# A change to a kernel

A Trainium2 kernel in raw Bass. Each change is traced through the code before it is run; then its result is given, and at the end why.

## The inputs

From the reference program:

~~~python
kernel_name = 'mk_adj_resnorm_d1_adj_128_269211'
_drawn_inputs = setup_inputs
def setup_inputs(seed: int = 0):
    np.random.seed(seed)
    _w = jnp.asarray
    def _rec_inputs():
        import jax
        import jax.numpy as jnp
        _gk = jax.random.key(seed)
        x = -9.806e-05 + 1 * jax.random.normal(jax.random.fold_in(_gk, 1), (8192, 128), jnp.float32)
        _a = jax.random.bernoulli(jax.random.fold_in(_gk, 2), 0.00390625, (8192, 8192))
        _a = jnp.logical_or(_a, jnp.eye(8192, dtype=bool))
        _af = _a.astype(jnp.float32)
        _af = _af * jax.random.uniform(jax.random.fold_in(_gk, 3), (8192, 8192), jnp.float32, 0.05, 1)
        adj = _af
        return x, adj
    x, adj = _rec_inputs()
    def _L0_gnn_setup():
        import jax, jax.numpy as jnp
        import numpy as np
        def _lap_mul(A, x):
            d = 1.0 / jnp.sqrt(jnp.sum(A, axis=-1))
            return d[:, None] * (A @ (d[:, None] * x))
        key = jax.random.key(seed)
        k1, k2, k3, k4, k5, k6 = jax.random.split(key, 6)
        N, D_IN, D_OUT = (4096, 128, 128)
        x = jax.random.normal(k1, (N, D_IN), dtype=jnp.float32)
        A = jax.random.uniform(k2, (N, N), dtype=jnp.float32)
        s1 = 1.0 / np.sqrt(D_IN)
        W1 = jax.random.uniform(k3, (D_IN, D_OUT), minval=-s1, maxval=s1, dtype=jnp.float32)
        b1 = jax.random.uniform(k4, (D_OUT,), minval=-s1, maxval=s1, dtype=jnp.float32)
        W2 = jax.random.uniform(k5, (D_IN, D_OUT), minval=-s1, maxval=s1, dtype=jnp.float32)
        b2 = jax.random.uniform(k6, (D_OUT,), minval=-s1, maxval=s1, dtype=jnp.float32)
        return {'x': x, 'A': A, 'W1': W1, 'b1': b1, 'W2': W2, 'b2': b2, 'sigma': 1, 'k': 4}
    _L0_gnn_all = _L0_gnn_setup()
    _L0_gnn_in = {k: v for k, v in _L0_gnn_all.items() if k in ('W1', 'b1', 'W2', 'b2', )}
    del _L0_gnn_all
    return {
        "x": x,
        "adj": adj,
        "L0_gnn_W1": _L0_gnn_in["W1"],
        "L0_gnn_b1": _L0_gnn_in["b1"],
        "L0_gnn_W2": _L0_gnn_in["W2"],
        "L0_gnn_b2": _L0_gnn_in["b2"],
    }
def setup_inputs(seed=0):
    import zlib
    import numpy as np
    out = dict(_drawn_inputs(seed))
    spreads = {}
    factors = {}
    for name, (base, spread) in spreads.items():
        noise = np.random.default_rng([zlib.crc32(name.encode()), seed]).standard_normal(out[name].shape)
        drawn = base * np.exp(spread * noise) if base else spread * noise
        out[name] = jnp.asarray(drawn.astype(out[name].dtype))
    for name, factor in factors.items():
        out[name] = (out[name] * factor).astype(out[name].dtype)
    return out
~~~

## The kernel

This version passes the check below. Parts that the changes do not touch are left out, as marked.

~~~python
import numpy as np
import concourse.bass as bass
from concourse import mybir
from contextlib import ExitStack
F32 = mybir.dt.float32
F32R = mybir.dt.float32r
U32 = mybir.dt.uint32
ALU = mybir.AluOpType
ACT = mybir.ActivationFunctionType
AX = mybir.AxisListType.X
N, D, P = 8192, 128, 128
T = N // P
BC = 512
B = N // BC
TB = BC // P
KNN, TOP = 4, 8
# ... lines 17 to 23 stand in the diff
SLOTS_A, SLOTS_B = 14, 4
SLOTS_2 = 6
# ... lines 26 to 31 stand in the diff
PIECES = GT // PT
RAW, SPLIT = 3, 2
LN_EPS, D2_EPS, SLOPE = 1e-5, 1e-10, 0.1
C_ID, C_WIN = 0, P
# ... lines 36 to 50 left out
def plan_ab():
# ... lines 52 to 62 left out
    for b in range(B):
        on_arrival = [q for q in loads[b] if q < b]
        ahead = sum(q < b - 1 for q in loads[b][:AHEAD + 1])
        late = [] if b == 0 else [(b - 1, b - 1)] + [(r, b - 1) for r in reversed(held(b - 1))]
        products.append([(b, q) for q in on_arrival[:ahead]] + late + [(b, q) for q in on_arrival[ahead:]])
# ... lines 68 to 77 stand in the diff
    closed = {b: max(prod_at[bq] for bq in flat if bq[0] == b) for b in range(B)}
    def left(n):
        b, q = one[n]
# ... lines 81 to 95 left out
    with ctx:
        top_of = {"next": -(-nc.sbuf_base // 64) * 64}
        def sb(name, shape, dt=F32, at=None):
            if at is None:
                at = top_of["next"]
                top_of["next"] += -(-int(np.prod(shape[1:])) * 4 // 64) * 64
            top_of[name] = at
            return nc.alloc_sbuf_tensor_at(name, shape, dt, offset=at)
        def sem(name):
            return ctx.enter_context(nc.semaphore(name))
        R1 = sb("R1", [P, 2 * N])
        R2 = sb("R2", [P, N])
        ring = sb("ring", [P, SLOTS_B, TB, BC])
        zh = sb("zh", [P, N], F32R)
        zl = sb("zl", [P, N], F32R)
        sqn = sb("sqn", [P, 2, BC], F32R)
        sel = sb("sel", [P, SQH, P], F32R)
        zst = sb("zst", [P, 2, 2, P], F32R)
        ident = sb("ident", [P, P])
        w1 = sb("w1", [P, D])
        w2 = sb("w2", [P, D])
        b1r = sb("b1r", [P, D])
        b2r = sb("b2r", [P, D])
# ... lines 119 to 123 left out
        d2s = sb("d2s", [P, T])
        sval_t = sb("sval_t", [P, T * KNN])
        tiny = sb("tiny", [P, 5, GT])
# ... lines 127 to 147 left out
        xgh = sb("xgh", [P, GT, D], F32R, at=over + 2 * SPLIT * PIECE * 4)
        acc = R2[:, 0:HB * BC]
# ... lines 150 to 153 left out
        xg = cut(GT * D).rearrange("p (j d) -> p j d", j=GT)
        flush = cut(BC)
        top = cut(GT * TOP).rearrange("p (j m) -> p j m", j=GT)
        place = cut(GT * TOP).bitcast(U32).rearrange("p (j m) -> p j m", j=GT)
        dist = cut(GT * KNN).rearrange("p (j m) -> p j m", j=GT)
        near = cut(GT * KNN).rearrange("p (j m) -> p j m", j=GT)
        sval = sval_t[:, :].rearrange("p (t m) -> p t m", t=T)
# ... lines 161 to 184 stand in the diff
        PS = ctx.enter_context(nc.psum_tensor("PS", [P, 8, BC], F32))
        gate = sem("gate")
        s_const = sem("s_const")
# ... lines 188 to 209 left out
        dve3 = sem("dve3")
        dve4 = sem("dve4")
        act1 = sem("act1")
        st_ok = sem("st_ok")
        gram = sem("gram")
        copied = sem("copied")
        placed = sem("placed")
        dist_ok = sem("dist_ok")
        near_ok = sem("near_ok")
        act3 = sem("act3")
        r2_ok = sem("r2_ok")
        root2_ok = sem("root2_ok")
# ... lines 222 to 254 stand in the diff
                self.eng, self.own, self.base, self.n = eng, own, base, 0
            def __call__(self, ins):
                self.n += 1
                ins.then_inc(self.own, 1)
                self.eng.wait_ge(self.own, self.base + self.n)
        def hold(eng):
            eng.sem_inc(gate, 1)
        def bcast(ap, n):
            return ap.unsqueeze(len(ap.shape)).to_broadcast(list(ap.shape) + [n])
        def newton(link, r, root, y0, a, y1):
            link(nc.vector.reciprocal(y0, root))
            link(nc.vector.tensor_tensor(a, y0, y0, ALU.mult))
            link(nc.vector.tensor_tensor(a, a, r, ALU.mult))
            link(nc.vector.tensor_scalar(a, a, -0.5, 1.5, ALU.mult, ALU.add))
            link(nc.vector.tensor_tensor(y1, y0, a, ALU.mult))
        blocks2 = list(reversed(range(B)))
        last_quad = {}
# ... lines 272 to 282 stand in the diff
        for k in range(late):
            at_k = (2 * k + 1) * NE // late
            turn[at_k // NE][at_k % NE].append((2, early + k))
        for k in range(early):
            at_k = 2 * NE + ((k + 1) * (GT - 2) * NE - 1) // early
            turn[at_k // NE][at_k % NE].append((1, k))
        @block.sync
        def _(sp):
            sp.dma_start(ident[:, :], consts[:, C_ID:C_ID + P]).then_inc(s_const, 16)
            sp.dma_start(e_raw, consts[:, C_E:C_E + SQH * P]).then_inc(s_const, 16)
            sp.dma_start(window, consts[:, C_WIN:C_WIN + WIN]).then_inc(s_const, 16)
            sp.dma_start(masks[:, :], consts[:, C_MASK:C_MASK + 2]).then_inc(s_const, 16)
            sp.dma_start(w1[:, :], W1).then_inc(s_const, 16)
            sp.dma_start(w2[:, :], W2).then_inc(s_const, 16)
            sp.dma_start(b1r[:, :], b1.partition_broadcast(P)).then_inc(s_const, 16)
            sp.dma_start(b2r[:, :], b2.partition_broadcast(P)).then_inc(s_const, 16)
            for n, (b, q) in enumerate(one + two):
                m = before_of[n]
                if m is not None and m >= n_one:
                    sp.wait_ge(prod2, m - n_one + 1)
                elif m is not None:
                    sp.wait_ge(rows_added, (B - 1) * (m // B) + max(m % B, 1))
                    if one[m] in prod_at:
                        sp.wait_ge(prod1, prod_at[one[m]])
                sp.dma_start(slots_a[slot_of[n]], at[b, q]).then_inc(ld_a[slot_of[n]], 16)
                if n == 1:
                    sp.dma_start(xs, x.rearrange("(t p) d -> p t d", p=P)).then_inc(s_x, 16)
            sp.wait_ge(prod2, len(two))
            sp.wait_ge(y_ok, B)
            sp.dma_start(xg, x[0:GT * P].rearrange("(t p) d -> p t d", p=P)).then_inc(s_xn, 16)
            def group_loads(g, first):
                for k in range(NP):
                    ib, p = k // PIECES, k % PIECES
                    if not first or k >= RAW:
                        sp.wait_ge(rest, g * NP + (k - RAW + 1))
                    half = p % (TB // PT) * PT
                    src = at[ib, bass.ds(g * (GT // TB) + p // (TB // PT), 1), :, half:half + PT, :]
                    sp.dma_start(raw[k % RAW], src.rearrange("o p k c -> p (o k) c")).then_inc(ld_b[k % RAW], 16)
                    if k == RAW - 1:
# ... lines 322 to 349 stand in the diff
            started = [0] * B
            def product(b, q):
                n = load_at[b, q]
                first = started[b] == 0
# ... lines 354 to 424 left out
            def scores(g, j, c, first):
# ... lines 426 to 430 left out
                for h in range(2):
                    cc = 2 * c + h
                    bank = PS[:, 2 * (c % 2) + h]
                    cols = slice(cc * BC, (cc + 1) * BC)
# ... lines 435 to 439 left out
            def piece(g, k):
                ib, p, s = k // PIECES, k % PIECES, k % SPLIT
                bank = PS[:, 4 + ib % 3]
                if p == 0:
                    if not (isinstance(g, int) and g == 0 and ib < 3):
                        pe.wait_ge(flushed, HB * g + ib - 2)
                    if ib == 0:
                        pe.wait_ge(xg_ok, g + 1)
                pe.wait_ge(rounded, NP * g + k + 1)
                for kk in range(PT):
                    t = p * PT + kk
                    pe.matmul(bank, xgh[:, t], ah[:, s, kk], start=p == 0 and kk == 0, stop=False)
                    pe.matmul(bank, xgl[:, t], ah[:, s, kk], start=False, stop=False)
                pe.wait_ge(rest, NP * g + k + 1)
                for kk in range(PT):
                    i = pe.matmul(bank, xgh[:, p * PT + kk], al[:, s, kk], start=False,
                                  stop=p == PIECES - 1 and kk == PT - 1)
                i.then_inc(prodb, 1)
            def group_pe(g):
                for j in range(GT):
                    for c in range(NE):
                        scores(g, j, c, isinstance(g, int) and g == 0)
                        for back, k in turn[j][c]:
                            if not isinstance(g, int) or g >= back:
                                piece(g - back, k)
            pe.wait_ge(sqn_ok, 1)
            for g in (0, 1, 2):
                group_pe(g)
            with pe.Fori(3, G) as g:
# ... lines 469 to 527 stand in the diff
            for b in range(B):
                act.wait_ge(sums_read, b + 1)
                act.activation(tiny[:, 0, 0:TB], rowsum[:, b * TB:(b + 1) * TB], ACT.Sqrt).then_inc(root_ok, 1)
# ... lines 531 to 555 left out
            def s_of_distances(g):
                act.wait_ge(dist_ok, g + 1)
                act.activation(dist, dist, ACT.Sqrt).then_inc(act3, 1)
                act.wait_ge(act3, g + 1)
                act.activation(near, dist, ACT.Exp, scale=-0.5).then_inc(near_ok, 1)
            def root_of_sums(g):
                act.wait_ge(r2_ok, g + 1)
                act.activation(tiny[:, 1], tiny[:, 0], ACT.Sqrt).then_inc(root2_ok, 1)
            def round_piece(g, k):
                turns = (NP // RAW) * g + k // RAW + 1
                n, k = NP * g + k, k % NP
                act.wait_ge(ld_b[k % RAW], 16 * turns)
                if not (isinstance(g, int) and n < SPLIT):
                    act.wait_ge(prodb, n - SPLIT + 1)
                act.activation(ah[:, k % SPLIT], raw[k % RAW], ACT.Copy).then_inc(rounded, 1)
            def flush_unit(g, ib):
                act.wait_ge(prodb, PIECES * (HB * g + ib + 1))
                if not (isinstance(g, int) and g == 0 and ib == 0):
                    act.wait_ge(added, HB * g + ib)
                act.activation(flush, PS[:, 4 + ib % 3], ACT.Copy).then_inc(flushed, 1)
            def group_act(g):
                first = isinstance(g, int) and g == 0
                for j in range(GT):
                    for c in range(NE):
# ... lines 580 to 584 left out
                        act.wait_ge(gram, NE * (GT * g + j) + c + 1)
                        act.activation(score[j % 2][:, c * EC:(c + 1) * EC],
                                       PS[:, 2 * (c % 2):2 * (c % 2) + 2].rearrange("p b c -> p (b c)"),
                                       ACT.Copy).then_inc(copied, 1)
# ... lines 589 to 598 left out
            round_piece(0, 0)
            for g in (1, 2):
                group_act(g)
# ... lines 602 to 642 stand in the diff
                if not (first and j < 2):
                    pool.wait_ge(gram, NE * (GT * g + j - 1))
                    hold(pool)
                t = (GT * g + j) * P
                pool.tensor_copy(zst[:, j % 2, 0], zh[:, bass.ds(t, P)]).then_inc(st_ok, 1)
                pool.tensor_copy(zst[:, j % 2, 1], zl[:, bass.ds(t, P)]).then_inc(st_ok, 1)
            def add_unit(g, ib):
                pool.wait_ge(flushed, HB * g + ib + 1)
                cols = acc[:, ib * BC:(ib + 1) * BC]
                pool.tensor_tensor(cols, cols, flush, ALU.add).then_inc(added, 1)
            def rest_of_piece(g, k):
                n, k = NP * g + k, k % NP
                pool.wait_ge(rounded, n + 1)
                pool.tensor_tensor(al[:, k % SPLIT], raw[k % RAW], ah[:, k % SPLIT].bitcast(F32), ALU.subtract)\
                    .then_inc(rest, 1)
            def group_pool(g):
                first = isinstance(g, int) and g == 0
# ... lines 660 to 675 left out
            rest_of_piece(0, 0)
            for g in (1, 2):
                group_pool(g)
            with pool.Fori(3, G - 1) as g:
# ... lines 680 to 714 stand in the diff
            v.memset(ones[:, :], 1.0).then_inc(dve, 1)
            link.n += 1
            v.wait_ge(s_const, 16 * 8)
            link(v.tensor_copy(sel[:, :, :].rearrange("p k m -> p (k m)"), e_raw))
            v.sem_inc(const_ok, 1)
# ... lines 720 to 730 left out
            def add_tiles(b):
                v.wait_ge(rows_added, (B - 1) * (b + 1))
                link(v.tensor_tensor(half, total[:, 0:2 * BC], total[:, 2 * BC:4 * BC], ALU.add))
                v.tensor_tensor(part, half[:, 0:BC], half[:, BC:2 * BC], ALU.add).then_inc(part_ok, 1)
# ... lines 735 to 737 left out
            def scale_xs(b):
                cols = slice(b * TB, (b + 1) * TB)
# ... lines 740 to 753 left out
            def make_y(pi):
# ... lines 755 to 758 left out
                cols = R2[:, b * BC:(b + 1) * BC]
# ... lines 760 to 776 left out
            def make_zl(pi):
                b = blocks2[pi]
                cols = slice(b * BC, (b + 1) * BC)
# ... lines 780 to 790 left out
            for h in range(2):
                hi = tmp[:, h * BC:(h + 1) * BC]
# ... lines 793 to 798 left out
            def base3(g):
                return K3 * g - (0 if is_first(g) else CHA + CHB)
            def find(g, j):
                before = 0 if is_first(g) else CHA if j == 0 else CHA + CHB
                v.wait_ge(copied, NE * (GT * g + j + 1))
                hold(v)
                v.max(top[:, j], score[j % 2]).then_inc(dve3, 1)
                v.wait_ge(dve3, base3(g) + before + j + 1)
                hold(v)
                v.max_index(place[:, j], top[:, j], score[j % 2]).then_inc(placed, 1)
            def chain_a(g):
                lk = Link(v, dve3, base3(g + 1))
                v.wait_ge(placed, GT * (g + 1))
# ... lines 812 to 814 left out
                v.tensor_scalar(dist, dist, 0.0, D2_EPS, ALU.max, ALU.add).then_inc(dist_ok, 1)
                hold(v)
                v.tensor_copy(sidx[:, bass.ds(g * GT, GT)], place[:, :, 0:KNN]).then_inc(idx_ok, 1)
                v.wait_ge(idx_ok, g + 1)
# ... lines 819 to 843 stand in the diff
                find(g, 0)
                if not is_first(g):
                    chain_b(g - 1, 1)
                for j in range(1, GT):
                    find(g, j)
# ... lines 849 to 931 stand in the diff
    adj = np.asarray(adj)
    at = np.ascontiguousarray(adj.reshape(B, BC, T // TB, TB, P).transpose(0, 2, 4, 3, 1))
    arrays = {
        "x": np.ascontiguousarray(x), "at": at,
        "W1": np.ascontiguousarray(L0_gnn_W1), "b1": np.ascontiguousarray(L0_gnn_b1),
        "W2": np.ascontiguousarray(L0_gnn_W2), "b2": np.ascontiguousarray(L0_gnn_b2),
        "consts": constants(),
    }
    nc = bacc.Bacc("TRN2", target_bir_lowering=False, num_devices=1)
# ... lines 941 to 946 stand in the diff
~~~

## The check

Each version is built for the chip and then run in the instruction-level simulator with its race detector on. The run must end, and the outputs must be finite and agree with the reference within bounds. A version can fail by a data race, a semaphore race, a deadlock, NaN or inf, wrong values, a read of memory that it has not written, or a refusal by the build. The simulator fills memory that was never written with NaN and refuses most reads of bytes that still belong to an earlier tile. The race detector takes semaphore waits and drains, with what follows from them, as order. Queue order serves between TensorE's matmuls and transposes, except in the row-tile case below; on another engine it does not order a compute instruction's write after an earlier compute instruction's read, whatever the distance. It also counts as data races, when nothing orders them, two engines on one PSUM bank and 32-partition quadrant, reads included; two matmuls from different row tiles of one tiling mode into one bank and quadrant; and two Pool instructions in which different Q7 cores both read or both write the same 16 partitions, the cores being counted from each operand's start partition. A wait on an engine's compute instruction covers its earlier compute instructions. Most reads of SBUF or PSUM bytes last written under another tensor's name are refused, padding included.

## Change 1, to the kernel above

~~~diff
--- before.py
+++ after.py
@@ -17,7 +17,6 @@
 GT = 8
 G = T // GT
 HB = 9
-HEAVY, LIGHT = 0, 1
 EC = 2 * BC
 NE = N // EC
 SQH = B // 2
@@ -26,6 +25,12 @@
 YB = 7
 DEFER = (0, 1, 2, 2, 3, 3, 3, 2, 2, 1, 0, 0, 0, 0, 0, 0)
 AHEAD = 3
+RAW_T = 4
+BY_POOL = 2
+LIGHTS, HEAVIES = range(HB), range(HB, B)
+LAST = (G - 1) * GT // TB
+FIN = (0, 1, 2, 9, 3, 10, 4, 11, 5, 12, 6, 7, 13, 8, 14, 15)
+FIN_AT = (27, 33, 39, 46, 52, 58, 65, 71, 77, 84, 90, 96, 103, 109, 116, 129)
 SLOT = TB * BC
 PT = 2
 PIECE = PT * BC
@@ -68,10 +73,17 @@
     products.append([(B - 1, B - 1)] + [(r, B - 1) for r in held(B - 1)])
     two = [(b, q) for b in reversed(range(B)) for q in range(b + 1, B) if b not in held(q)]
     return loads, products, two
-def build(nc, x, at, W1, b1, W2, b2, consts, out, xs_dram):
+def plan_tail():
+    quads = [(HB, h) for h in range(LAST)]
+    quads += [(b, h) for b in LIGHTS for h in range(LAST, B)]
+    quads += [(HB, h) for h in range(LAST, B)]
+    quads += [(b, h) for b in HEAVIES[1:] for h in range(B)]
+    return quads
+def build(nc, x, at, W1, b1, W2, b2, consts, out, xs_dram, xh_dram, xl_dram):
     loads, products, two = plan_ab()
     one = [(b, q) for b in range(B) for q in loads[b]]
     n_one = len(one)
+    tail = plan_tail()
     load_at = {bq: n for n, bq in enumerate(one)}
     flat = [bq for part_ in products for bq in part_]
     prod_at = {bq: n + 1 for n, bq in enumerate(flat)}
@@ -161,24 +173,27 @@
         sidx = cut(T * KNN).bitcast(U32).rearrange("p (t m) -> p t m", t=T)
         assert at_[0] + GT * D <= N
         xgl = sb("xgl", [P, GT, D], F32R, at=top_of["R2"] + 4 * at_[0])
-        xsc = R1[:, 0:N].rearrange("p (t d) -> p t d", d=D)
+        xsh = sb("xsh", [P, T, D], F32R, at=top_of["zh"])
+        xsl = sb("xsl", [P, T, D], F32R, at=top_of["zl"])
+        raw_t = [R1[:, k * SLOT:(k + 1) * SLOT].rearrange("p (k c) -> p k c", c=BC) for k in range(RAW_T - 1)]
+        raw_t.append(sb("raw_last", [P, TB, BC], at=top_of["sqn"])[:, :, :])
+        ah_t = [sb(f"ah_t{k}", [P, TB, BC], F32R, at=top_of["ring"] + k * SLOT * 4) for k in range(2)]
+        al_t = [sb("al_t0", [P, TB, BC], F32R, at=top_of["ring"] + 2 * SLOT * 4),
+                sb("al_t1", [P, TB, BC], F32R, at=top_of["R1"] + (RAW_T - 1) * SLOT * 4)]
         bt = [N]
         def cut1(n):
             bt[0] += n
             return R1[:, bt[0] - n:bt[0]]
-        gx = [cut1(TB * KNN * D).rearrange("p (j m d) -> p (j m) d", j=TB, m=KNN) for _ in range(2)]
+        gx = [cut1(TB * KNN * D).rearrange("p (j m d) -> p j m d", j=TB, m=KNN) for _ in range(2)]
         gs = [cut1(BC).rearrange("p (j d) -> p j d", j=TB) for _ in range(2)]
         yf = [cut1(BC) for _ in range(2)]
         xb = [cut1(BC).rearrange("p (j d) -> p j d", j=TB) for _ in range(2)]
         res = [cut1(BC).rearrange("p (j d) -> p j d", j=TB) for _ in range(2)]
-        small = sb("small", [P, 2 * TB * (2 * KNN + 1 + 6 + 2 + 1)])
+        small = sb("small", [P, 2 * TB * (6 + 2 + 1)])
         ct = [0]
         def cut2(n):
             ct[0] += n
             return small[:, ct[0] - n:ct[0]]
-        gidx = [cut2(TB * KNN).bitcast(U32) for _ in range(2)]
-        gval = [cut2(TB * KNN) for _ in range(2)]
-        gd2 = [cut2(TB) for _ in range(2)]
         stats = [cut2(TB * 6).rearrange("p (j s) -> p j s", j=TB) for _ in range(2)]
         mv = [cut2(TB * 2).rearrange("p (j s) -> p j s", j=TB) for _ in range(2)]
         rstd = [cut2(TB) for _ in range(2)]
@@ -222,33 +237,36 @@
         s_xn = sem("s_xn")
         xg_ok = sem("xg_ok")
         s_xg = sem("s_xg")
+        s_xg_last = sem("s_xg_last")
         acc0 = sem("acc0")
         ld_b = [sem(f"ld_b{s}") for s in range(RAW)]
         prodb = sem("prodb")
         flushed = sem("flushed")
         added = sem("added")
-        s_xsc = sem("s_xsc")
-        ld_c = [sem(f"ld_c{s}") for s in range(SLOTS_B)]
-        prod4 = sem("prod4")
+        s_split = sem("s_split")
+        s_xs = [sem(f"s_xs{k}") for k in range(3)]
+        ld_t = [sem(f"ld_t{k}") for k in range(RAW_T)]
         rounded = sem("rounded")
         rest = sem("rest")
         idx_ok = sem("idx_ok")
         xgh_ok = sem("xgh_ok")
-        def pair(name):
-            return [sem(f"{name}_{k}") for k in ("heavy", "light")]
-        dve4, fin = pair("dve4"), pair("fin")
-        gi_ok = pair("gi_ok")
-        s_gx = pair("s_gx")
-        wt_ok = pair("wt_ok")
-        gs_ok = pair("gs_ok")
-        u_ok = pair("u_ok")
-        yf_ok = pair("yf_ok")
-        v_ok = pair("v_ok")
-        s_xb = pair("s_xb")
-        var_ok = pair("var_ok")
-        std_ok = pair("std_ok")
-        out_ok = pair("out_ok")
-        s_out = pair("s_out")
+        rnd_t = sem("rnd_t")
+        al_pool = sem("al_pool")
+        al_dve = sem("al_dve")
+        prod_t = sem("prod_t")
+        light_ok = sem("light_ok")
+        s_gx = [sem(f"s_gx{k}") for k in range(2)]
+        wt_ok = sem("wt_ok")
+        gs_ok = sem("gs_ok")
+        u_ok = sem("u_ok")
+        yf_light = sem("yf_light")
+        yf_heavy = sem("yf_heavy")
+        v_ok = sem("v_ok")
+        s_xb = [sem(f"s_xb{k}") for k in range(2)]
+        var_ok = sem("var_ok")
+        std_ok = sem("std_ok")
+        out_ok = sem("out_ok")
+        s_out = [sem(f"s_out{k}") for k in range(2)]
         block = ctx.enter_context(nc.Block())
         class Link:
             def __init__(self, eng, own, base):
@@ -272,11 +290,20 @@
         for n, (b, q) in enumerate(two):
             last_quad[b] = n + 1
         CHA, CHB = 2, 9
-        TWO = HB - (B - HB)
         def is_first(n):
             return isinstance(n, int) and n == 0
-        def lights(s):
-            return [2 * s, 2 * s + 1] if isinstance(s, int) and s < TWO else [s + TWO]
+        n_light = [sum(b in LIGHTS for b in FIN[:f + 1]) for f in range(B)]
+        n_heavy = [f + 1 - n_light[f] for f in range(B)]
+        def wait_rest(eng, u):
+            if u < BY_POOL:
+                eng.wait_ge(al_pool, u + 1)
+            else:
+                eng.wait_ge(al_dve, u - BY_POOL + 1)
+        def wait_yf(eng, f):
+            if FIN[f] in LIGHTS:
+                eng.wait_ge(yf_light, n_light[f])
+            else:
+                eng.wait_ge(yf_heavy, n_heavy[f])
         LATE, NP = 2, HB * PIECES
         early, late = (HB - LATE) * PIECES, LATE * PIECES
         turn = [[[] for _ in range(NE)] for _ in range(GT)]
@@ -322,28 +349,38 @@
                         sp.wait_ge(xg_ok, g + 1)
                         dst = xs_dram[bass.ds(g * GT * P, GT * P)]
                         sp.dma_start(dst.rearrange("(t p) d -> p t d", p=P), xg).then_inc(s_xg, 16)
-                        if not (isinstance(g, int) and g == G - 1):
-                            sp.wait_ge(s_xg, 16 * (g + 1))
-                            src = x[bass.ds((g + 1) * GT * P, GT * P)]
-                            sp.dma_start(xg, src.rearrange("(t p) d -> p t d", p=P)).then_inc(s_xn, 16)
+                        dst = xh_dram[bass.ds(g, 1)].rearrange("o p t d -> p (o t) d")
+                        sp.dma_start(dst, xgh[:, :, :].bitcast(F32)).then_inc(s_split, 16)
+                        dst = xl_dram[bass.ds(g, 1)].rearrange("o p t d -> p (o t) d")
+                        sp.dma_start(dst, xgl[:, :, :].bitcast(F32)).then_inc(s_split, 16)
+                        sp.wait_ge(s_xg, 16 * (g + 1))
+                        src = x[bass.ds((g + 1) * GT * P, GT * P)]
+                        sp.dma_start(xg, src.rearrange("(t p) d -> p t d", p=P)).then_inc(s_xn, 16)
             group_loads(0, True)
             with sp.Fori(1, G - 1) as g:
                 group_loads(g, False)
-            group_loads(G - 1, False)
-            sp.wait_ge(s_xg, 16 * G)
-            sp.wait_ge(placed, T)
-            sp.dma_start(xsc, xs_dram.rearrange("(t p) d -> p t d", p=P)).then_inc(s_xsc, 16)
-            sp.wait_ge(prodb, G * NP)
-            def step_loads(s, first):
-                for h in range(B):
-                    slot = h % SLOTS_B
-                    if not first or h >= SLOTS_B:
-                        sp.wait_ge(prod4, s * B + (h - SLOTS_B + 1))
-                    src = at[bass.ds(HB + s, 1), h]
-                    sp.dma_start(ring[:, slot], src.rearrange("o p k c -> p (o k) c")).then_inc(ld_c[slot], 16)
-            step_loads(0, True)
-            with sp.Fori(1, B - HB) as s:
-                step_loads(s, False)
+            def load_t(u):
+                b, h = tail[u]
+                if u >= RAW_T:
+                    wait_rest(sp, u - RAW_T)
+                sp.dma_start(raw_t[u % RAW_T], at[b, h]).then_inc(ld_t[u % RAW_T], 16)
+            def load_xs(g):
+                dst = xsh[:, g * GT:(g + 1) * GT].bitcast(F32)
+                sp.dma_start(dst, xh_dram[g]).then_inc(s_xs[g >= 2], 16)
+                dst = xsl[:, g * GT:(g + 1) * GT].bitcast(F32)
+                sp.dma_start(dst, xl_dram[g]).then_inc(s_xs[g >= 2], 16)
+            sp.wait_ge(s_split, 32 * (G - 1))
+            sp.wait_ge(gram, NE * T)
+            sp.wait_ge(placed, T - 1)
+            load_xs(0)
+            load_t(0)
+            load_xs(1)
+            for u in range(1, RAW_T):
+                load_t(u)
+            for g in range(2, G - 1):
+                load_xs(g)
+            for u in range(RAW_T, len(tail)):
+                load_t(u)
         @block.tensor
         def _(pe):
             pe.wait_ge(const_ok, 1)
@@ -469,59 +506,64 @@
                 group_pe(g)
             for k in range(early, NP):
                 piece(G - 2, k)
-            for k in range(NP):
-                piece(G - 1, k)
-            pe.wait_ge(s_xsc, 16)
-            pe.wait_ge(flushed, HB * G)
-            def quads(s, hs):
-                for h in hs:
-                    slot = h % SLOTS_B
-                    pe.wait_ge(ld_c[slot], 16 * ((B // SLOTS_B) * s + h // SLOTS_B + 1))
-                    if h == 0 and not is_first(s):
-                        pe.wait_ge(yf_ok[HEAVY], s)
-                    for kk in range(TB):
-                        i = pe.matmul(PS[:, HEAVY], xsc[:, h * TB + kk], ring[:, slot, kk],
-                                      start=h == 0 and kk == 0, stop=h == B - 1 and kk == TB - 1)
-                    i.then_inc(prod4, 1)
-            def gathered(k, n):
-                if k == LIGHT and not is_first(n):
-                    pe.wait_ge(yf_ok[k], n)
-                pe.wait_ge(gs_ok[k], n + 1)
-                for j in range(TB):
-                    i = pe.matmul(PS[:, k, j * P:(j + 1) * P], gs[k][:, j], ident[:, :],
-                                  start=k == LIGHT, stop=True, skip_group_check=True)
-                i.then_inc(u_ok[k], 1)
-            def times_w2(k, n):
-                pe.wait_ge(yf_ok[k], n + 1)
-                if not is_first(n):
-                    pe.wait_ge(var_ok[k], n)
-                for j in range(TB):
-                    i = pe.matmul(PS[:, 2 + k, j * P:(j + 1) * P], yf[k][:, j * P:(j + 1) * P], w2[:, :],
+            pe.wait_ge(copied, NE * T)
+            pe.wait_ge(flushed, HB * (G - 1))
+            def quad(u):
+                b, h = tail[u]
+                light, s = b in LIGHTS, u % 2
+                bank = PS[:, 2 + b % 2] if light else PS[:, (b - HB) % 2]
+                first, last = h == (LAST if light else 0), h == B - 1
+                if first and light and b >= 2:
+                    pe.wait_ge(light_ok, b - 1)
+                if first and not light and b >= HB + 2:
+                    pe.wait_ge(yf_heavy, b - HB - 1)
+                if light:
+                    pe.wait_ge(xg_ok, G)
+                elif h < 4:
+                    pe.wait_ge(s_xs[0], 64)
+                elif h < LAST:
+                    pe.wait_ge(s_xs[1], 32 * (G - 3))
+                else:
+                    pe.wait_ge(s_xs[2], 32)
+                pe.wait_ge(rnd_t, u + 1)
+                for k in range(TB):
+                    t = h * TB + k
+                    hi = xgh[:, t % GT] if light else xsh[:, t]
+                    lo = xgl[:, t % GT] if light else xsl[:, t]
+                    pe.matmul(bank, hi, ah_t[s][:, k], start=first and k == 0, stop=False)
+                    pe.matmul(bank, lo, ah_t[s][:, k], start=False, stop=False)
+                wait_rest(pe, u)
+                for k in range(TB):
+                    t = h * TB + k
+                    hi = xgh[:, t % GT] if light else xsh[:, t]
+                    i = pe.matmul(bank, hi, al_t[s][:, k], start=False, stop=last and k == TB - 1)
+                i.then_inc(prod_t, 1)
+            def gathered(f):
+                light = FIN[f] in LIGHTS
+                bank = PS[:, 4 + f % 2] if light else PS[:, (FIN[f] - HB) % 2]
+                if f >= 2:
+                    wait_yf(pe, f - 2)
+                pe.wait_ge(gs_ok, f + 1)
+                for j in range(TB):
+                    i = pe.matmul(bank[:, j * P:(j + 1) * P], gs[f % 2][:, j], ident[:, :],
+                                  start=light, stop=True, skip_group_check=True)
+                i.then_inc(u_ok, 1)
+            def times_w2(f):
+                wait_yf(pe, f)
+                if f >= 2:
+                    pe.wait_ge(var_ok, f - 1)
+                for j in range(TB):
+                    i = pe.matmul(PS[:, 6 + f % 2, j * P:(j + 1) * P], yf[f % 2][:, j * P:(j + 1) * P], w2[:, :],
                                   start=True, stop=True)
-                i.then_inc(v_ok[k], 1)
-            def step_pe(s):
-                ls = lights(s)
-                quads(s, [0, 1])
-                if not is_first(s):
-                    times_w2(HEAVY, s - 1)
-                quads(s, [2, 3, 4])
-                gathered(LIGHT, ls[0])
-                quads(s, [5, 6])
-                times_w2(LIGHT, ls[0])
-                quads(s, [7, 8, 9, 10, 11])
-                if len(ls) > 1:
-                    gathered(LIGHT, ls[1])
-                    quads(s, [12, 13])
-                    times_w2(LIGHT, ls[1])
-                    quads(s, [14, 15])
-                else:
-                    quads(s, [12, 13, 14, 15])
-                gathered(HEAVY, s)
-            for s in range(TWO):
-                step_pe(s)
-            with pe.Fori(TWO, B - HB) as s:
-                step_pe(s)
-            times_w2(HEAVY, B - HB - 1)
+                i.then_inc(v_ok, 1)
+            for u in range(len(tail)):
+                quad(u)
+                for f in range(B):
+                    if u == FIN_AT[f]:
+                        gathered(f)
+                    if u == FIN_AT[f] + 2:
+                        times_w2(f)
+            times_w2(B - 1)
         @block.scalar
         def _(act):
             saved = 0
@@ -602,41 +644,63 @@
             with act.Fori(3, G) as g:
                 group_act(g)
             for k in range(early, NP):
-                round_piece(G - 2, k + 1)
+                if k + 1 < NP:
+                    round_piece(G - 2, k + 1)
                 if k % PIECES == 0:
                     flush_unit(G - 2, k // PIECES - 1)
-            s_of_distances(G - 1)
-            root_of_sums(G - 1)
-            for k in range(NP):
-                if k + 1 < NP:
-                    round_piece(G - 1, k + 1)
-                if k % PIECES == 0:
-                    flush_unit(*((G - 1, k // PIECES - 1) if k else (G - 2, HB - 1)))
-            flush_unit(G - 1, HB - 1)
-            def block_io(k, n, row):
-                if not is_first(n):
-                    act.wait_ge(out_ok[k], n)
-                act.dma_start(xb[k], x[bass.ds(row, BC)].rearrange("(t p) d -> p t d", p=P)).then_inc(s_xb[k], 16)
-                if k == HEAVY:
-                    act.wait_ge(u_ok[k], n + 1)
-                    if not is_first(n):
-                        act.wait_ge(v_ok[k], n)
-                    act.activation(yf[k], PS[:, k], ACT.Copy).then_inc(yf_ok[k], 1)
-                act.wait_ge(var_ok[k], n + 1)
-                act.activation(rstd[k], mv[k][:, :, 1], ACT.Sqrt).then_inc(std_ok[k], 1)
-                act.wait_ge(out_ok[k], n + 1)
-                act.dma_start(out[bass.ds(row, BC)].rearrange("(t p) d -> p t d", p=P), res[k])\
-                   .then_inc(s_out[k], 16)
-            def step_act(s):
-                for l in lights(s):
-                    block_io(LIGHT, l, l * BC)
-                block_io(HEAVY, s, (HB + s) * BC)
-            for s in range(TWO):
-                step_act(s)
-            with act.Fori(TWO, B - HB) as s:
-                step_act(s)
-            act.wait_ge(s_out[HEAVY], 16 * (B - HB))
-            act.wait_ge(s_out[LIGHT], 16 * HB)
+            flush_unit(G - 2, HB - 1)
+            act.wait_ge(prodb, NP * (G - 1))
+            def round_t(u):
+                act.wait_ge(ld_t[u % RAW_T], 16 * (u // RAW_T + 1))
+                if u >= 2:
+                    act.wait_ge(prod_t, u - 1)
+                act.activation(ah_t[u % 2][:, :, :], raw_t[u % RAW_T], ACT.Copy).then_inc(rnd_t, 1)
+            def load_xb(f):
+                if f >= 2:
+                    act.wait_ge(out_ok, f - 1)
+                src = x[FIN[f] * BC:(FIN[f] + 1) * BC]
+                act.dma_start(xb[f % 2], src.rearrange("(t p) d -> p t d", p=P)).then_inc(s_xb[f % 2], 16)
+            def weigh(f, j):
+                act.wait_ge(s_gx[f % 2], 16 * TB * KNN * (f // 2 + 1))
+                t = FIN[f] * TB + j
+                for m in range(KNN):
+                    i = act.activation(gx[f % 2][:, j, m], gx[f % 2][:, j, m], ACT.Copy, scale=sval[:, t, m:m + 1])
+                i.then_inc(wt_ok, 1)
+            def heavy_y(f):
+                act.wait_ge(u_ok, f + 1)
+                if f >= 2:
+                    act.wait_ge(v_ok, f - 1)
+                act.activation(yf[f % 2], PS[:, (FIN[f] - HB) % 2], ACT.Copy).then_inc(yf_heavy, 1)
+            def root_var(f):
+                act.wait_ge(var_ok, f + 1)
+                act.activation(rstd[f % 2], mv[f % 2][:, :, 1], ACT.Sqrt).then_inc(std_ok, 1)
+            def store(f):
+                act.wait_ge(out_ok, f + 1)
+                dst = out[FIN[f] * BC:(FIN[f] + 1) * BC]
+                act.dma_start(dst.rearrange("(t p) d -> p t d", p=P), res[f % 2]).then_inc(s_out[f % 2], 16)
+            for u in range(len(tail)):
+                round_t(u)
+                if u == 1:
+                    s_of_distances(G - 1)
+                if u == 2:
+                    root_of_sums(G - 1)
+                    act.wait_ge(placed, T)
+                for f in range(B):
+                    if u == FIN_AT[f] - 3:
+                        load_xb(f)
+                    if 0 <= u - FIN_AT[f] + 7 < TB:
+                        weigh(f, u - FIN_AT[f] + 7)
+                    if u == FIN_AT[f] + 1 and FIN[f] in HEAVIES:
+                        heavy_y(f)
+                    if u == FIN_AT[f] + 6:
+                        root_var(f)
+                    if u == FIN_AT[f] + 8:
+                        store(f)
+            heavy_y(B - 1)
+            root_var(B - 1)
+            store(B - 1)
+            for k in range(2):
+                act.wait_ge(s_out[k], 16 * B // 2)
         @block.gpsimd
         def _(pool):
             def stationary(g, j, first):
@@ -680,35 +744,33 @@
                 group_pool(g)
             group_pool(G - 1)
             for k in range(early, NP):
-                rest_of_piece(G - 2, k + 1)
+                if k + 1 < NP:
+                    rest_of_piece(G - 2, k + 1)
                 if k % PIECES == 0:
                     add_unit(G - 2, k // PIECES - 1)
-            for k in range(NP):
-                if k + 1 < NP:
-                    rest_of_piece(G - 1, k + 1)
-                if k % PIECES == 0:
-                    add_unit(*((G - 1, k // PIECES - 1) if k else (G - 2, HB - 1)))
-            add_unit(G - 1, HB - 1)
-            pool.wait_ge(s_xg, 16 * G)
-            def gather(k, n):
-                pool.wait_ge(gi_ok[k], n + 1)
-                hold(pool)
-                for i in range(TB * KNN):
-                    pool.indirect_dma_start(
-                        gx[k][:, i], None, xs_dram,
-                        bass.IndirectOffsetOnAxis(ap=gidx[k][:, i:i + 1], axis=0)).then_inc(s_gx[k], 16)
-            gather(LIGHT, 0)
-            gather(HEAVY, 0)
-            def step_gathers(s):
-                for l in lights(s):
-                    if not (isinstance(l, int) and l == HB - 1):
-                        gather(LIGHT, l + 1)
-                if not (isinstance(s, int) and s == B - HB - 1):
-                    gather(HEAVY, s + 1)
-            for s in range(TWO):
-                step_gathers(s)
-            with pool.Fori(TWO, B - HB - 1) as s:
-                step_gathers(s)
+            add_unit(G - 2, HB - 1)
+            for u in range(BY_POOL):
+                pool.wait_ge(rnd_t, u + 1)
+                pool.tensor_tensor(al_t[u % 2][:, :, :], raw_t[u % RAW_T], ah_t[u % 2][:, :, :].bitcast(F32),
+                                   ALU.subtract).then_inc(al_pool, 1)
+            pool.wait_ge(xg_ok, G)
+            dst = xs_dram[(G - 1) * GT * P:G * GT * P]
+            pool.dma_start(dst.rearrange("(t p) d -> p t d", p=P), xg).then_inc(s_xg_last, 16)
+            pool.wait_ge(gram, NE * T)
+            pool.dma_start(xsh[:, (G - 1) * GT:].bitcast(F32), xgh[:, :, :].bitcast(F32)).then_inc(s_xs[2], 16)
+            pool.dma_start(xsl[:, (G - 1) * GT:].bitcast(F32), xgl[:, :, :].bitcast(F32)).then_inc(s_xs[2], 16)
+            pool.wait_ge(idx_ok, G)
+            pool.wait_ge(s_xg, 16 * (G - 1))
+            pool.wait_ge(s_xg_last, 16)
+            for f in range(B):
+                if f >= 2:
+                    pool.wait_ge(gs_ok, f - 1)
+                for j in range(TB):
+                    for m in range(KNN):
+                        pool.indirect_dma_start(
+                            gx[f % 2][:, j, m], None, xs_dram,
+                            bass.IndirectOffsetOnAxis(ap=sidx[:, FIN[f] * TB + j, m:m + 1], axis=0))\
+                            .then_inc(s_gx[f % 2], 16)
         @block.vector
         def _(v):
             link = Link(v, dve, 0)
@@ -819,25 +881,35 @@
                 hold(v)
             def chain_b(g, behind):
                 lk = Link(v, dve3, base3(g + 1) + CHA + behind)
-                tiles, d2g = bass.ds(g * GT, GT), tiny[:, 4]
+                near_sums(g, lk)
+                scale_of_rows(g, lk)
+                scale_xg(g, lk)
+                assert lk.n == CHB
+            def near_sums(g, lk):
+                tiles = bass.ds(g * GT, GT)
                 v.wait_ge(near_ok, g + 1)
                 lk(v.tensor_reduce(tiny[:, 2], near, AX, ALU.add))
                 v.tensor_tensor(tiny[:, 0], tiny[:, 2], rowsum[:, tiles], ALU.add).then_inc(r2_ok, 1)
                 v.wait_ge(r2_ok, g + 1)
                 hold(v)
                 lk(v.tensor_copy(sval[:, tiles], near))
+            def scale_of_rows(g, lk):
+                tiles, d2g = bass.ds(g * GT, GT), tiny[:, 4]
                 v.wait_ge(root2_ok, g + 1)
                 newton(lk, tiny[:, 0], tiny[:, 1], tiny[:, 3], tiny[:, 2], d2g)
                 hold(v)
                 lk(v.tensor_copy(d2s[:, tiles], d2g))
+            def scale_xg(g, lk):
+                d2g = tiny[:, 4]
                 v.wait_ge(s_xn, 16 * (g + 1))
                 lk(v.tensor_tensor(xg, xg, bcast(d2g, D), ALU.mult))
                 if not is_first(g):
                     v.wait_ge(prodb, NP * g)
+                    hold(v)
+                    v.wait_ge(s_split, 32 * g)
                 v.tensor_copy(xgh[:, :, :], xg).then_inc(xgh_ok, 1)
                 v.wait_ge(xgh_ok, g + 1)
                 v.tensor_tensor(xgl[:, :, :], xg, xgh[:, :, :].bitcast(F32), ALU.subtract).then_inc(xg_ok, 1)
-                assert lk.n == CHB
             def group_dve(g):
                 if not is_first(g):
                     chain_a(g - 1)
@@ -849,83 +921,87 @@
             group_dve(0)
             with v.Fori(1, G) as g:
                 group_dve(g)
+            lt = Link(v, dve4, 0)
+            def rest_t(u):
+                v.wait_ge(rnd_t, u + 1)
+                if u >= 2:
+                    v.wait_ge(prod_t, u - 1)
+                v.tensor_tensor(al_t[u % 2][:, :, :], raw_t[u % RAW_T], ah_t[u % 2][:, :, :].bitcast(F32),
+                                ALU.subtract).then_inc(al_dve, 1)
+            def light_sum(b):
+                v.wait_ge(prod_t, tail.index((b, B - 1)) + 1)
+                cols = acc[:, b * BC:(b + 1) * BC]
+                v.tensor_tensor(cols, cols, PS[:, 2 + b % 2], ALU.add).then_inc(light_ok, 1)
+            def neighbours(f):
+                v.wait_ge(wt_ok, TB * (f + 1))
+                lt(v.tensor_tensor(gx[f % 2][:, :, 0:2], gx[f % 2][:, :, 0:2], gx[f % 2][:, :, 2:4], ALU.add))
+                if f >= 2:
+                    v.wait_ge(u_ok, f - 1)
+                v.tensor_tensor(gs[f % 2], gx[f % 2][:, :, 0], gx[f % 2][:, :, 1], ALU.add).then_inc(gs_ok, 1)
+            def light_y(f):
+                v.wait_ge(u_ok, f + 1)
+                v.wait_ge(light_ok, FIN[f] + 1)
+                if f >= 2:
+                    v.wait_ge(v_ok, f - 1)
+                v.tensor_tensor(yf[f % 2], PS[:, 4 + f % 2], acc[:, FIN[f] * BC:(FIN[f] + 1) * BC], ALU.add)\
+                 .then_inc(yf_light, 1)
+            def add_bias(f):
+                v.wait_ge(s_xb[f % 2], 16 * (f // 2 + 1))
+                lt(v.tensor_tensor(xb[f % 2], xb[f % 2], b2r[:, :].unsqueeze(1).to_broadcast([P, TB, D]), ALU.add))
+            def residual(f):
+                v.wait_ge(v_ok, f + 1)
+                for j in range(TB):
+                    t = FIN[f] * TB + j
+                    i = v.scalar_tensor_tensor(xb[f % 2][:, j], PS[:, 6 + f % 2, j * P:(j + 1) * P], d2s[:, t:t + 1],
+                                               xb[f % 2][:, j], ALU.mult, ALU.add)
+                lt(i)
+            def moments(f):
+                for j in range(TB):
+                    i = v.bn_stats(stats[f % 2][:, j], xb[f % 2][:, j])
+                lt(i)
+                for j in range(TB):
+                    i = v.bn_aggr(mv[f % 2][:, j], stats[f % 2][:, j])
+                lt(i)
+                v.tensor_scalar(mv[f % 2][:, :, 1], mv[f % 2][:, :, 1], LN_EPS, None, ALU.add).then_inc(var_ok, 1)
+            def normalize(f):
+                v.wait_ge(std_ok, f + 1)
+                lt(v.reciprocal(rstd[f % 2], rstd[f % 2]))
+                if f >= 2:
+                    v.wait_ge(s_out[f % 2], 16 * (f // 2))
+                for j in range(TB):
+                    i = v.tensor_scalar(res[f % 2][:, j], xb[f % 2][:, j], mv[f % 2][:, j, 0:1],
+                                        rstd[f % 2][:, j:j + 1], ALU.subtract, ALU.mult)
+                i.then_inc(out_ok, 1)
             chain_a(G - 1)
-            chain_b(G - 1, 0)
-            LKF, LKD = 2, 7
-            v.wait_ge(added, HB * G)
-            def fetch(k, n):
-                lk = Link(v, dve4[k], LKF * n)
-                tiles = bass.ds(((HB + n) if k == HEAVY else n) * TB, TB)
-                if not is_first(n):
-                    v.wait_ge(gs_ok[k], n)
-                hold(v)
-                lk(v.tensor_copy(gidx[k], sidx[:, tiles].rearrange("p t m -> p (t m)")))
-                hold(v)
-                lk(v.tensor_copy(gval[k], sval[:, tiles].rearrange("p t m -> p (t m)")))
-                assert lk.n == LKF
-                v.sem_inc(gi_ok[k], 1)
-            def weigh(k, n):
-                v.wait_ge(s_gx[k], 16 * TB * KNN * (n + 1))
-                i = v.tensor_tensor(gx[k], gx[k], bcast(gval[k], D), ALU.mult)
-                i.then_inc(wt_ok[k], 1)
-                v.wait_ge(wt_ok[k], n + 1)
-                if not is_first(n):
-                    v.wait_ge(u_ok[k], n)
-                v.tensor_reduce(gs[k], gx[k].rearrange("p (j m) d -> p j d m", m=KNN), AX, ALU.add)\
-                 .then_inc(gs_ok[k], 1)
-            def finish(k, n):
-                lk = Link(v, fin[k], LKD * n)
-                ib = (HB + n) if k == HEAVY else n
-                if k == LIGHT:
-                    v.wait_ge(u_ok[k], n + 1)
-                    if not is_first(n):
-                        v.wait_ge(v_ok[k], n)
-                    v.tensor_tensor(yf[k], PS[:, k], acc[:, bass.ds(n * BC, BC)], ALU.add).then_inc(yf_ok[k], 1)
-                hold(v)
-                lk(v.tensor_copy(gd2[k], d2s[:, bass.ds(ib * TB, TB)]))
-                v.wait_ge(s_xb[k], 16 * (n + 1))
-                lk(v.tensor_tensor(xb[k], xb[k], b2r[:, :].unsqueeze(1).to_broadcast([P, TB, D]), ALU.add))
-                v.wait_ge(v_ok[k], n + 1)
-                for j in range(TB):
-                    i = v.scalar_tensor_tensor(xb[k][:, j], PS[:, 2 + k, j * P:(j + 1) * P], gd2[k][:, j:j + 1],
-                                               xb[k][:, j], ALU.mult, ALU.add)
-                lk(i)
-                hold(v)
-                for j in range(TB):
-                    i = v.bn_stats(stats[k][:, j], xb[k][:, j])
-                lk(i)
-                hold(v)
-                for j in range(TB):
-                    i = v.bn_aggr(mv[k][:, j], stats[k][:, j])
-                lk(i)
-                v.tensor_scalar(mv[k][:, :, 1], mv[k][:, :, 1], LN_EPS, None, ALU.add).then_inc(var_ok[k], 1)
-                v.wait_ge(std_ok[k], n + 1)
-                lk(v.reciprocal(rstd[k], rstd[k]))
-                if not is_first(n):
-                    v.wait_ge(s_out[k], 16 * n)
-                for j in range(TB):
-                    i = v.tensor_scalar(res[k][:, j], xb[k][:, j], mv[k][:, j, 0:1], rstd[k][:, j:j + 1],
-                                        ALU.subtract, ALU.mult)
-                lk(i)
-                assert lk.n == LKD
-                v.sem_inc(out_ok[k], 1)
-            fetch(LIGHT, 0)
-            fetch(HEAVY, 0)
-            def step_dve(s):
-                for l in lights(s):
-                    weigh(LIGHT, l)
-                    if not (isinstance(l, int) and l == HB - 1):
-                        fetch(LIGHT, l + 1)
-                    finish(LIGHT, l)
-                weigh(HEAVY, s)
-                if not (isinstance(s, int) and s == B - HB - 1):
-                    fetch(HEAVY, s + 1)
-                finish(HEAVY, s)
-            for s in range(TWO):
-                step_dve(s)
-            with v.Fori(TWO, B - HB - 1) as s:
-                step_dve(s)
-            step_dve(B - HB - 1)
+            lk = Link(v, dve3, base3(G) + CHA)
+            for u in range(BY_POOL, len(tail)):
+                if u == 3:
+                    near_sums(G - 1, lk)
+                if u == 4:
+                    scale_of_rows(G - 1, lk)
+                    scale_xg(G - 1, lk)
+                    v.wait_ge(added, HB * (G - 1))
+                rest_t(u)
+                for b in LIGHTS:
+                    if u == tail.index((b, B - 1)) + 2:
+                        light_sum(b)
+                for f in range(B):
+                    if u == FIN_AT[f] - 3:
+                        neighbours(f)
+                    if u == FIN_AT[f] + 1 and FIN[f] in LIGHTS:
+                        light_y(f)
+                    if u == FIN_AT[f] + 2:
+                        add_bias(f)
+                    if u == FIN_AT[f] + 4:
+                        residual(f)
+                    if u == FIN_AT[f] + 5:
+                        moments(f)
+                    if u == FIN_AT[f] + 6:
+                        normalize(f)
+            add_bias(B - 1)
+            residual(B - 1)
+            moments(B - 1)
+            normalize(B - 1)
 def kernel(x, adj, L0_gnn_W1, L0_gnn_b1, L0_gnn_W2, L0_gnn_b2):
     import concourse.bacc as bacc
     from concourse.bass_utils import run_bass_kernel_spmd
@@ -941,6 +1017,7 @@
     ins = {k: nc.dram_tensor(k, a.shape, F32, kind="ExternalInput").ap() for k, a in arrays.items()}
     out = nc.dram_tensor("out", (N, D), F32, kind="ExternalOutput").ap()
     xs_dram = nc.dram_tensor("xs_dram", (N, D), F32, kind="Internal").ap()
-    build(nc, **ins, out=out, xs_dram=xs_dram)
+    xh_dram, xl_dram = (nc.dram_tensor(n, (G, P, GT, D), F32, kind="Internal").ap() for n in ("xh_dram", "xl_dram"))
+    build(nc, **ins, out=out, xs_dram=xs_dram, xh_dram=xh_dram, xl_dram=xl_dram)
     r = run_bass_kernel_spmd(nc, [arrays], core_ids=[0])
     return r.results[0]["out"]
~~~

### Trace

1. The hunks, in order.
- Constants: `RAW_T`, `BY_POOL`, `FIN`, `FIN_AT`, `LAST` replace `HEAVY`/`LIGHT`. `plan_tail` lists the tail quads, and two DRAM tensors appear.
- Memory: `xsh`/`xsl` over `zh`/`zl`; `raw_t` in R1 and over `sqn`; `ah_t`, `al_t0` over `ring`; `al_t1` in R1. `gidx`, `gval`, `gd2` go.
- Semaphores: `s_split`, `s_xs`, `ld_t`, `rnd_t`, `al_pool`, `al_dve`, `prod_t`, `light_ok`; the pairs become single ones or parity pairs.
- SP: stores of `xgh`/`xgl`, no pieces for group 7, then `load_t` and `load_xs`.
- PE: `quad`, `gathered`, `times_w2` on banks 0-1, 2-3, 4-5, 6-7.
- ACT: `round_t`, `weigh`, `heavy_y`, I/O. Pool: two residues, three copies, gathers.
- DVE: `chain_b` split into three, then the tail.

2. Sizes. T=64, G=8, TB=4, B=16, LAST=7*8//4=14. The tail has 14+18+2+96=130 quads, u=0..129. Light b sits at u=14+2b and 15+2b; heavy 9 ends at 33, 10 at 49, 11 at 65, 12 at 81, 13 at 97, 14 at 113, 15 at 129. The `FIN_AT` values for heavies are 46, 58, 71, 84, 103, 116, 129, none before its sum is complete.

3. Are pieces of group 7 still expected somewhere? The Fori on PE runs `g - back`, so g=7 does the early pieces of 6, and the loop after it the late ones. ACT and Pool guard `k + 1 < NP`, so neither asks for a load of group 7. SP's last `group_loads` is g=6. The counts 36*7=252 for `prodb` and 9*7=63 for `flushed` and `added` match. This closes.

4. `s_split`: each g in 0..6 adds 32. `scale_xg(g)` waits `32 * g` before overwriting `xgh`, and SP stores group g only after `xg_ok` g+1, so no later DMA fills an earlier count. `load_xs` waits 224, all seven groups. `s_xn` reaches 16+7*16=128, what `scale_xg(7)` asks.

5. Does the tail overwrite live bytes? `load_t` follows `gram >= 512` and `placed >= 63`. The definition of `score` is left out; with two alternating scores filling R1, the lower half was last read for j=6, whose `max_index` is the 63rd `placed`. `sqn`+`sel` are 4096+4096 bytes and adjacent, `raw_last` is 8192, and their PE readers are covered by `gram`. `xsh` over `zh` waits on `gram` too; Pool's `zst` copies precede the matmuls counted there. The upper half of R1 is reached by gathers after `idx_ok` 8 and by `xb` after ACT's `placed >= 64`.

6. The ring: could `al_t0` at +16 KiB hit `xgh`? `over` is not printed. Raw 12 KiB, `ah` 8, `al` 8 and `xgh` 4 total exactly the ring's 32 KiB; that packing would put `xgh` at +28 KiB, clear of 0..24 KiB. The choice of R1 for `al_t1` fits that layout. The old pieces end before `act.wait_ge(prodb, NP * (G - 1))`, and PE's count implies Pool's `rest` reads finished.
R1: slots 0-2 raw, slot 3 `al_t1`, then 8192 floats taken by `cut1` (2*2048 + 8*512 = 8192), ending exactly at 16384.

7. The start of the tail, for a cycle. `round_t(0)`, `round_t(1)` need only loads; Pool supplies `al_pool` 1, 2; PE quad 0 needs `s_xs[0] >= 64`, from `load_xs(0)` and `load_xs(1)`, four DMAs. ACT at u=1 waits `dist_ok` 8 from `chain_a(7)`, issued before DVE's loop. DVE at u=3 runs `near_sums` after `rest_t(2)`, which needs `round_t(2)`, issued before ACT's wait for `r2_ok`. DVE at u=4 finds `root2_ok` 8. `lk` counts 2+6+1=9=CHB from the same base. No cycle.
u=4 needs `s_xs[1]` at 32*5=160: g=2..6, two DMAs each. `s_xs[2]` at 32 comes from Pool after `xg_ok` 8, wanted at u=32.

8. A middle trip, u=18 (light 2, bank 2): PE waits `light_ok >= 1`, given by `light_sum(0)` at DVE u=17, after `rest_t(17)` and with `prod_t >= 16`. That product precedes u=18, so it completes. Reuse: `rest_t` and `round_t` wait `prod_t >= u-1`; SP reloads after the residue of u-4. Both banks and buffers are released by completion counts.

9. Heavy banks: b=11 at u=50 waits `yf_heavy` 1, from ACT at u=47; b=15 at u=114 waits 5, from u=104. Is the gathered term added rather than written? `start=light` is False there, the group's first matmul covered all 512 columns and no other start hits that bank in between, so bits are set, and the Trainium skill's PSUM page says such a matmul accumulates. For lights each start covers its own 128 columns; clearing bits keeps data.

10. The finish chain, f=3 (block 9, FIN_AT 46): gathers after `gs_ok` 2; weigh at 39..42, four `wt_ok`; neighbours at 43 waits 16; gathered at 46; `heavy_y` at 47; `times_w2` at 48; residual 50; moments 51; root and normalize 52; store 54. Each producer step is earlier or, at 52, ACT's root follows `round_t(52)` and DVE follows `rest_t(52)`, so neither blocks the other. For f=15 steps past 129 stand after the loops in the same order. `s_gx` adds 256 per f and parity, and f+2 is gated by `gs_ok`, so no increments mix.

11. DVE's own write-after-read: `moments(f)` writes `mv` last read by `normalize(f-2)`. `add_bias(f)` waits `s_xb`, whose load waited `out_ok` f-1, so the read is covered. `rstd` is written by ACT after `var_ok` f+1, which follows the same chain. `yf` by either engine waits `v_ok` f-1. `gs` waits `u_ok` f-1. `res` waits `s_out`. When f-2 is heavy, bank 4+f%2 was last read for an earlier light f, and `times_w2` of that f waited for its `yf_light`. All close.

12. `sval` is read by ACT from u=20 at the earliest, for group 7 from u=109; `prod_t` 19 rests on `al_dve`, after `near_sums`. `sidx` is covered by `idx_ok` 8. `xs_dram` is complete after `s_xg` 112 and `s_xg_last` 16.

13. Operand legality. `xsh` is F32R but filled by DMA through `.bitcast(F32)`, so the DMA casts nothing, as the DMA page requires for SP. Does the build insist that an F32R matmul operand come from an F32R compute write? `sel` was copied by VectorE from `e_raw`, which hints at such a rule but does not show it; the Trainium skill does not say. The values were already rounded on `xgh`, so numerically nothing is lost. `ACT.Copy` with a `[P, 1]` scale is an allowed operand form by the ScalarE page. Pool touches no PSUM.

14. Values: `xgh`, `xgl` times `ah`, plus `xgh` times `al`, drops only lo*lo, as the light pieces already did.

Weighing: no race, cycle or stale read was found. The riskiest access is the reuse of `zh` as `xsh`, closed by `sp.wait_ge(gram, NE * T)`. The remaining exposure is a builder refusal over DMA-filled F32R operands, then the unprinted `over`. The forecast is a pass.

Verdict before the run: it passes the check (chance of passing: 70 in 100).

### Result

The version passed the check. It also gave the right result on a Trainium2 chip.

## Why change 1 passed

A near version deadlocked:

~~~text
DeadlockException: Deadlock detected!
simulate(): machine quiescent with 29 timeline(s) still parked — deadlock:
  core 0 I-10822: parked on SemWait { wait: SyncWait { sync_type: semaphore, id: 189, ant_name: Some("out_ok"), wait_mode: sem_ge_imm, wait_value: Some(1), wait_reg: None }, receive_overhead_ns: 4 }
  core 0 I-12450: parked on SemWait { wait: SyncWait { sync_type: semaphore, id: 180, ant_name: Some("gs_ok"), wait_mode: sem_ge_imm, wait_value: Some(3), wait_reg: None }, receive_overhead_ns: 8 }
[cut]
~~~

From that version to this one:

~~~diff
--- before.py
+++ after.py
@@ -30,5 +30,5 @@
 LIGHTS, HEAVIES = range(HB), range(HB, B)
 LAST = (G - 1) * GT // TB
-FIN = (0, 1, 2, 3, 9, 4, 5, 10, 6, 7, 11, 8, 12, 13, 14, 15)
+FIN = (0, 1, 2, 9, 3, 10, 4, 11, 5, 12, 6, 7, 13, 8, 14, 15)
 FIN_AT = (27, 33, 39, 46, 52, 58, 65, 71, 77, 84, 90, 96, 103, 109, 116, 129)
 SLOT = TB * BC
@@ -513,5 +513,5 @@
                 light, s = b in LIGHTS, u % 2
                 bank = PS[:, 2 + b % 2] if light else PS[:, (b - HB) % 2]
-                first, last = h == (LAST if light else 0), light and h == B - 1
+                first, last = h == (LAST if light else 0), h == B - 1
                 if first and light and b >= 2:
                     pe.wait_ge(light_ok, b - 1)
@@ -687,5 +687,5 @@
                     act.wait_ge(placed, T)
                 for f in range(B):
-                    if u == FIN_AT[f] - 8:
+                    if u == FIN_AT[f] - 3:
                         load_xb(f)
                     if 0 <= u - FIN_AT[f] + 7 < TB:
~~~

The easiest break is ACT's in-order loop waiting for a result that needs a later trip of the same loop. `load_xb(f)` waits `out_ok >= f-1`, which `normalize(f-2)` supplies on DVE at trip FIN_AT[f-2]+6, after that trip's `rest_t`. That needs ACT's `round_t` of the same trip.

At `FIN_AT[f] - 8`, f=2 blocks ACT at u=31 on `out_ok` 1. DVE gives it at u=33, after `rest_t(33)`, which needs `rnd_t` 34; ACT has made 32. This is the message's `out_ok` 1 wait. The `gs_ok` 3 wait is likely Pool's at f=4, since `neighbours(2)` stands at u=36.

`FIN_AT[f] - 3` keeps it right: f=2 waits at u=36. Entries two apart in `FIN_AT` differ by at least 12, against the 9 needed; the old offset needed 14. The rule and the cycle come from the code's waits; the printed part of the message shows the `out_ok` wait, not DVE's wait for `rnd_t`.

The old `FIN` would likely have blocked later too (not run): block 9 finished at 52, so `yf_heavy` came at u=53, while block 11 at u=50 waits for it and `round_t(52)` waits for quad 50. The new order gives it at u=47.

The trace in hindsight. The forecast was right.

Steps 7 to 10 decided it, but with a gap: step 10 walks f=3 through weighing, sums and store yet leaves out `load_xb(3)` at u=43. Step 11 uses its `out_ok` wait only as protection for `mv` and `rstd`. So the wait that deadlocked the near version was never placed against DVE's trips. Step 9 did close the `yf_heavy` reuse: 47 before 50, and 104 before 114.

Steps 5 and 6 rested partly on the unprinted `score` and `over`, and step 13 left DMA-filled F32R operands open. The result settles that the build accepts them, that the check finds no overlap, and that the chip run gave the right result.

To carry over. When a tail is unrolled into one trip loop per engine, place every wait, loads included, at its trip number and check that the engine that satisfies it needs no later trip of the waiting engine.
